# A change to a kernel

A Trainium2 kernel in raw Bass. Each change is traced through the code before it is run; then its result is given, and at the end why.

## The inputs

From the reference program:

~~~python
kernel_name = 'mk_decoder_postln_d1_seqx_r8_4ce92a'
~~~

The reference program's inputs, by name, type and shape:

~~~text
x: float32 [16, 64, 256]
ctx_512: float32 [16, 64, 64]
L0_attn_slope_rate: float32 [16, 1, 1]
L0_attn_w_qkv: float32 [256, 6144]
L0_attn_w_gate: float32 [256, 2048]
L0_attn_w_out: float32 [2048, 256]
L0_attn_rms_weight: float32 [2048]
L0_xattn_Wc: float32 [256, 256]
L0_xattn_bc: float32 [256]
L0_ffn_Wg: float32 [8, 256]
L0_ffn_w1: float32 [8, 704, 256]
L0_ffn_w3: float32 [8, 704, 256]
L0_ffn_w2: float32 [8, 256, 704]
~~~

## The kernel

This version passes the check below. Parts that the changes do not touch are left out, as marked.

~~~python
from contextlib import ExitStack
import concourse.bass as bass
import concourse.mybir as mybir
from concourse.alu_op_type import AluOpType as ALU
ACT = mybir.ActivationFunctionType
F32 = mybir.dt.float32
F32R = mybir.dt.float32r
I32 = mybir.dt.int32
U32 = mybir.dt.uint32
AX_X = mybir.AxisListType.X
P = 128
BATCHES, SEQ, HID = 16, 64, 256
T = BATCHES * SEQ
KT = HID // P
TT = T // P
H, D = 16, 128
HALF = 512
TH = HALF // P
PAIRS = H // 2
STEPS = 2 * H
GROUPS, HD = 4, 16
XH = GROUPS * 4
CTX = GROUPS * HD
VW = 2 * HD + 2
ROWS = 32
NR = P // ROWS
E, INTER = 8, 704
ITILES = -(-INTER // P)
HB = INTER // 2
SLOTS = 3
# ... lines 31 to 36 stand in the diff
TABLE = MAX_TILES + 2
EPS_RMS = 1e-6
EPS_LN = 1e-5
def decoder_layer(nc, d):
    with ExitStack() as ctx:
        def sb(name, shape, dt=F32):
            return ctx.enter_context(nc.sbuf_tensor(name, shape, dt))
        def psum(name):
            return ctx.enter_context(nc.psum_tensor(name, [P, 512], F32))
        def sem(name):
            return ctx.enter_context(nc.semaphore(name))
        acc = sb("acc", [P, TT, HID])
# ... lines 49 to 52 left out
        before = sb("before", [P, P])
        mhalf = sb("mhalf", [P, TT])
        eps_ln = sb("eps_ln", [P, 1])
        off1 = sb("off1", [P, TT])
        off2 = sb("off2", [P, TT])
# ... lines 58 to 64 stand in the diff
            wf_h.append(split_sb(f"wf_h{i}", F32R))
            wf_l.append(split_sb(f"wf_l{i}", F32R))
        splits.close()
        x1T = [sb(f"x1T_{i}", [P, KT, P]) for i in range(2)]
        prob = [sb(f"prob{i}", [P, XH, SEQ]) for i in range(2)]
        probT = [sb(f"probT{i}", [P, 4, P]) for i in range(2)]
        xoT = sb("xoT", [P, KT, P])
        x2T = sb("x2T", [P, KT, P])
# ... lines 73 to 78 stand in the diff
        wg = sb("wg", [P, KT, E])
        bc = sb("bc", [P, HID])
# ... lines 81 to 88 stand in the diff
        ms = sb("ms", [P, TT])
# ... lines 90 to 101 stand in the diff
        lower = sb("lower", [P, TT])
        upper = sb("upper", [P, TT])
        ratio = sb("ratio", [P, TT])
# ... lines 105 to 109 left out
        tiles_of = sb("tiles_of", [P, E])
# ... lines 111 to 124 left out
        free_at = sb("free_at", [P, E], I32)
        seen = sb("seen", [P, 3])
        steps = sb("steps", [P, 2], I32)
# ... lines 128 to 137 stand in the diff
        ctx_rows = early("ctx_rows", [P, BATCHES, CTX])
        x_raw = early("x_raw", [P, KT, T])
        xh = early("xh", [P, KT, T], F32R)
        xl = early("xl", [P, KT, T], F32R)
        wa_raw = [early(f"w{a}_raw", [P, KT, 3, D]) for a in range(2)]
        wv_raw = early("wv_raw", [P, KT, 2, D])
# ... lines 144 to 161 left out
        o_sq = [early(f"o_sq{i}", [P, HALF]) for i in range(2)]
        sq_acc = early("sq_acc", [P, T])
# ... lines 164 to 171 left out
        y_rows = [sb(f"y_rows{i}", [P, HID]) for i in range(2)]
# ... lines 173 to 180 left out
        ps_s, ps_o, ps_y0, ps_y1 = (psum(n) for n in ("ps_s", "ps_o", "ps_y0", "ps_y1"))
# ... lines 182 to 196 left out
        s_zero = sem("sums_zeroed")
        s_hi = sem("hi_made")
        s_wasp = [sem(f"w{a}_split") for a in range(2)]
        s_wvsp = sem("wv_split")
        s_wosp = sem("wo_split")
        s_pq, s_pk, s_pg, s_pv = sem("q_projected"), sem("k_projected"), sem("g_projected"), sem("v_projected")
        s_q, s_k, s_g, s_v = sem("q_ready"), sem("k_ready"), sem("g_ready"), sem("v_ready")
        s_s, s_p, s_o, s_go, s_sq = sem("scores_done"), sem("p_ready"), sem("o_done"), sem("go_ready"), sem("o_squared")
        s_sqa = sem("squares_added")
# ... lines 206 to 211 left out
        s_zt, s_xz, s_rc = sem("zero_tile"), sem("x_sorted_zeroed"), sem("routing_constants")
        s_xr, s_yz = sem("x_rows_loaded"), sem("y_sorted_zeroed")
        s_kz, s_vz = sem("k_zeroed"), sem("v_zeroed")
        s_kl, s_cl, s_wl = sem("k_loaded"), sem("ctx_loaded"), sem("cross_weights_loaded")
        s_va = sem("v_arranged")
# ... lines 217 to 230 left out
        s_slots, s_scat, s_ordered = sem("slots_ready"), sem("rows_scattered"), sem("slots_ordered")
# ... lines 232 to 235 left out
        s_ew = sem("expert_weights_loaded")
        s_wf = [sem(f"chunk_loaded{i}") for i in range(2)]
        s_wfh, s_wfl = sem("chunk_high_made"), sem("chunk_low_made")
        s_sth, s_stl = [[sem(f"chunk_{n}_stored{i}") for i in range(2)] for n in ("high", "low")]
# ... lines 240 to 248 left out
        s_yst = [sem(f"y_stored{i}") for i in range(2)]
# ... lines 250 to 279 left out
        def one(t, i):
            return t[0:1, i:i + 1] if isinstance(i, int) else t[0:1, bass.ds(i, 1)]
        @block.sync
        def _(sp):
            def load_wa(i, a):
                sp.dma_start(wa_raw[a][:, :, :, :], d["wa"][2 * i + a]).then_inc(s_wa[a], 16)
            def load_wv(i):
# ... lines 287 to 328 stand in the diff
                             ).then_inc(s_x[c], 16)
                if c == 0:
                    load_wa(0, 0)
                    load_wv(0)
# ... lines 333 to 382 stand in the diff
            for e in range(SLOTS):
                load_expert(e)
            sp.wait_ge(s_tab, 1)
            for e in range(SLOTS, E):
                free = sp.value_load(free_at[0:1, e - SLOTS:e - SLOTS + 1], min_val=1, max_val=MAX_TILES + 1)
                sp.wait_ge(s_yd, free)
                load_expert(e)
            for t0, t1 in ((0, TT // 2), (TT // 2, TT - 2), (TT - 2, TT)):
                sp.wait_ge(s_x3, t1)
                sp.dma_start(d["out"].rearrange("(t p) n -> p t n", p=P)[:, t0:t1, :],
                             acc[:, t0:t1, :]).then_inc(s_out, 16)
            sp.wait_ge(s_out, 48)
        @block.scalar
        def _(act):
            act.dma_start(slope[:, :], d["slope"].to_broadcast([P, H])).then_inc(s_slope, 16)
# ... lines 398 to 411 left out
            def high(s):
                a, c = s // 2, s % 2
                nc.scalar.activation(go_h[a][:, c * HALF:(c + 1) * HALF], go[s % 2][:, :], ACT.Copy).then_inc(s_gh, 1)
            def step(it, s, first):
                n = 4 * it + s
                par = s % 2
                act.wait_ge(s_pq, n + 1)
                if not (first and s < 2):
                    act.wait_ge(s_s, n - 1)
                nc.scalar.activation(qT[par][:, :], ps_q[:, :], ACT.Silu).then_inc(s_q, 1)
                if s < 2:
                    values(4 * it + 2 * s, s, 0, not first, it)
                act.wait_ge(s_pk, n + 1)
                nc.scalar.activation(kT[par][:, :], ps_k[:, :], ACT.Silu).then_inc(s_k, 1)
                if s < 2:
                    values(4 * it + 2 * s + 1, s, 1, False, it)
                if not (first and s == 0):
                    act.wait_ge(s_go, n)
                    if not (first and s < 3):
                        act.wait_ge(s_sqa, n - 2)
                    nc.scalar.activation(o_sq[1 - par][:, :], ps_o[:, :], ACT.Square).then_inc(s_sq, 1)
# ... lines 433 to 445 stand in the diff
                rows = slice(hh * SEQ, (hh + 1) * SEQ)
# ... lines 447 to 459 stand in the diff
                ins = nc.scalar.activation(heads, heads, ACT.Exp)
                if f == 1:
                    ins.then_inc(s_pe, 1)
# ... lines 463 to 468 left out
            for p in CROSS_STEPS:
# ... lines 470 to 492 left out
                if has(p + 3):
# ... lines 494 to 496 left out
                    nc.scalar.activation(x1T[(p + 3) % 2][:, :, :].rearrange("p k t -> p (k t)"),
                                         ps_o[:, 0:HID], ACT.Copy, scale=HD ** -0.5).then_inc(s_x1T, 1)
                if has(p - 1):
                    act.wait_ge(s_x2t, p)
                    if p >= 2:
# ... lines 502 to 508 stand in the diff
            def row_at(i):
                return act.value_load(one(row, i), min_val=0, max_val=E * T - P)
            first_rows = [row_at(i) for i in range(2)]
# ... lines 512 to 514 left out
            act.wait_ge(s_dif, 1)
            nc.scalar.activation(ratio[:, :], ratio[:, :], ACT.Exp).then_inc(s_rexp, 1)
            def expert_stage(i, par, h, t, y):
# ... lines 518 to 525 stand in the diff
                if h:
                    for c in range(2):
                        act.wait_ge(s_h[c], i + 1)
# ... lines 529 to 532 left out
                if t:
                    act.wait_ge(s_tt, i + 2)
                    if later(i, 1):
                        act.wait_ge(s_h[1], i)
                    nc.scalar.activation(xt_h[nxt][:, :, :].rearrange("p k t -> p (k t)"), ps_x1[:, 0:HID], ACT.Copy
# ... lines 538 to 544 stand in the diff
                        act.wait_ge(s_yd, i)
                    nc.scalar.activation(hidT_h[par][:, 0:4, :].rearrange("p k t -> p (k t)"), ps_s[:, :], ACT.Copy
                                         ).then_inc(s_hTh[0], 1)
                    nc.scalar.activation(hidT_h[par][:, 4:6, :].rearrange("p k t -> p (k t)"), ps_o[:, 0:2 * P],
# ... lines 549 to 551 left out
        def _(pool):
# ... lines 553 to 556 left out
            nc.gpsimd.affine_select(out=visible[:, :], in_=visible[:, :], compare_op=ALU.is_ge, fill=0.0,
                                    base=0, pattern=[[1, P]], channel_multiplier=-1).then_inc(s_vis, 1)
            pool.wait_ge(s_vis, 2)
            nc.gpsimd.memset(visible[0:SEQ, SEQ:P], 0.0).then_inc(s_vis, 1)
            pool.wait_ge(s_dist, 1)
            pool.wait_ge(s_vis, 3)
            nc.gpsimd.tensor_tensor(dist[:, :], dist[:, :], visible[:, :], ALU.mult).then_inc(s_dist, 1)
            nc.gpsimd.memset(zero[:, :], 0.0).then_inc(s_zt, 1)
# ... lines 565 to 574 left out
            nc.gpsimd.memset(eps_ln[:, :], EPS_LN).then_inc(s_const, 1)
            pool.wait_ge(s_cm, 2)
            nc.gpsimd.affine_select(out=ident[:, :], in_=ident[:, :], compare_op=ALU.not_equal, fill=1.0,
# ... lines 578 to 601 stand in the diff
                    pool.wait_ge(eps_ready, count)
                nc.gpsimd.tensor_tensor(out, var, mhalf[:, 0:out.shape[1]], ALU.pow).then_inc(done, 1)
            pool.wait_ge(s_const, 4)
            pool.wait_ge(s_ms, 1)
            for ts in (slice(0, 1), slice(1, TT)):
                inv_root(rms_r[:, ts], ms[:, ts], None, s_rms, 1, None)
            pool.wait_ge(s_wl, 48)
            def scatter(q):
                pool.wait_ge(s_pos, 2 * q + 2)
# ... lines 611 to 617 stand in the diff
                        in_=x2[:, q, :], in_offset=None).then_inc(s_scat, 16)
            def root_and_offset(q, mv, rs, off, eps_and_root, done):
                inv_root(rs[:, q:q + 1], mv[:, q, 1:2], eps_and_root, eps_and_root, 2 * q + 1, eps_ln[:, :])
                pool.wait_ge(eps_and_root, 2 * q + 2)
                nc.gpsimd.tensor_scalar(off[:, q:q + 1], mv[:, q, 0:1], rs[:, q:q + 1], -1.0, ALU.mult, ALU.mult
                                        ).then_inc(done, 1)
            for p in CROSS_STEPS:
                if has(p + 3):
                    q = p + 3
                    pool.wait_ge(s_x1, q + 1)
                    nc.gpsimd.tensor_tensor(acc[:, q, :], x_rows[:, q, :], bc[:, :], ALU.add).then_inc(s_x1b, 1)
# ... lines 629 to 642 left out
            def stored(counts, nth):
                n = [pool.value_load(counts[0:1, par:par + 1], min_val=0, max_val=16 * MAX_TILES)
                     for par in range(2)]
                for par in range(2):
                    pool.wait_ge(s_yst[par], n[par])
                nc.gpsimd.tensor_tensor(seen[:, nth - 1:nth], ones[:, 0:1], ones[:, 0:1], ALU.add).then_inc(s_seen, 1)
                pool.wait_ge(s_seen, nth)
            pool.wait_ge(s_tab, 1)
            nc.gpsimd.tensor_tensor(seen[:, 0:1], ones[:, 0:1], ones[:, 0:1], ALU.add).then_inc(s_seen, 1)
            pool.wait_ge(s_ordered, 1)
# ... lines 653 to 659 left out
            for half in range(2):
                ts = slice(half * TT // 2, (half + 1) * TT // 2)
                pool.wait_ge(s_c4, (half + 1) * TT // 2)
                inv_root(rs3[:, ts], mv3[:, ts, 1], s_e3, s_r3, half + 1, eps_ln[:, :].to_broadcast([P, TT // 2]))
        @block.vector
        def _(dve):
# ... lines 666 to 668 left out
            nc.vector.tensor_tensor(decay[:, :, :], dist[:, None, :].to_broadcast([P, H, P]),
                                    slope[:, :, None].to_broadcast([P, H, P]), ALU.mult).then_inc(s_arg, 1)
# ... lines 671 to 691 left out
            nc.vector.tensor_tensor(wa_l[0][:, :, :, :], wa_raw[0][:, :, :, :], wa_h[0][:, :, :, :],
                                    ALU.subtract).then_inc(s_wasp[0], 1)
            dve.wait_ge(s_ah, 2)
            nc.vector.tensor_tensor(wv_l[:, :, :], wv_raw[:, :, :, :].rearrange("p k a e -> p k (a e)"),
                                    wv_h[:, :, :], ALU.subtract).then_inc(s_wvsp, 1)
            split_x(1, 2)
            dve.wait_ge(s_exp, 1)
            nc.vector.tensor_tensor(decay[:, :, :], decay[:, :, :],
                                    visible[:, None, :].to_broadcast([P, H, P]), ALU.mult).then_inc(s_decay, 1)
            dve.wait_ge(s_small, 16)
            nc.vector.tensor_scalar(rms_w[:, :], rms_w[:, :], 0.5, None, ALU.mult).then_inc(s_half, 1)
            dve.wait_ge(s_half, 1)
            def mask(m, s, it_of, early):
# ... lines 705 to 712 left out
                nc.vector.tensor_tensor(pT[s % 2][:, :].rearrange("p (j i) -> p j i", j=TH),
                                        ps_s[:, :].rearrange("p (j i) -> p j i", j=TH),
                                        head.to_broadcast([P, TH, P]), ALU.mult).then_inc(s_p, 1)
            def gate(m, s):
                dve.wait_ge(s_o, m + 1)
                dve.wait_ge(s_g, m + 1)
                nc.vector.scalar_tensor_tensor(out=go[s % 2][:, :], in0=tg[s % 2][:, :],
                                               scalar=1.0, in1=ps_o[:, :], op0=ALU.add, op1=ALU.mult
                                               ).then_inc(s_go, 1)
            def low(m, s):
# ... lines 723 to 725 left out
                nc.vector.tensor_tensor(go_l[a][:, toks], go[s % 2][:, :], go_h[a][:, toks],
                                        ALU.subtract).then_inc(s_gl, 1)
            def add_out(i, c):
                for b in range(2):
                    dve.wait_ge(s_y[b], 2 * i + c + 1)
                    part = acc[:, TH * c + 2 * b:TH * c + 2 * b + 2, :].rearrange("p t n -> p (t n)")
                    nc.vector.tensor_tensor(part, part, ps_y[b][:, :], ALU.add).then_inc(s_ya[b], 1)
            def step(it, s, first):
                n = 4 * it + s
                last_it = it - 1 if s == 0 else it
                if not (first and s == 0):
                    mask(n - 1, (s - 1) % 4, last_it, first and s < 3)
                    if not (first and s == 1):
                        low(n - 2, (s - 2) % 4)
                if s == 0:
                    if not first:
                        dve.wait_ge(s_pg, n)
                    split_a(it, 1, 3 * it + 3)
                if not (first and s == 0):
                    if not first and s in (1, 2):
# ... lines 746 to 757 stand in the diff
                for a in range(2):
                    r = rms_w[:, 2 * it + a:2 * it + a + 1] if isinstance(it, int) \
                        else rms_w[:, bass.ds(2 * it + a, 1)]
                    nc.vector.tensor_scalar(wo_h[:, a, :], wo_raw[:, a, :], r, None, ALU.mult).then_inc(s_woh, 1)
                for a in range(2):
                    r = rms_w[:, 2 * it + a:2 * it + a + 1] if isinstance(it, int) \
                        else rms_w[:, bass.ds(2 * it + a, 1)]
                    dve.wait_ge(s_woh, 2 * it + a + 1)
                    ins = nc.vector.scalar_tensor_tensor(out=wo_l[:, a, :], in0=wo_raw[:, a, :], scalar=r,
                                                         in1=wo_h[:, a, :], op0=ALU.mult, op1=ALU.subtract)
                ins.then_inc(s_wosp, 1)
# ... lines 769 to 776 stand in the diff
                            split_a(it + 1, 0, 3 * it + 4)
# ... lines 778 to 809 stand in the diff
                    dve.wait_ge(s_pvx, p + 1)
                    got = ps_x[:, 0:XH // 2 * VW].rearrange("p (j c) -> p j c", c=VW)
# ... lines 812 to 819 stand in the diff
                    if p >= 1:
                        dve.wait_ge(s_xot, p)
                    tt(xo[:, :].rearrange("p (j h d) -> p j h d", h=2, d=HD),
                       got[:, :, 0:2 * HD].rearrange("p j (h d) -> p j h d", h=2),
                       prec[:, :].rearrange("p (j h) -> p j h", h=2)[:, :, :, None]
                       .to_broadcast([P, XH // 2, 2, HD]), ALU.mult).then_inc(s_xo, 1)
                if has(p - 3):
                    q = p - 3
                    dve.wait_ge(s_cnt, q + 1)
                    for k in range(2):
                        nc.vector.tensor_tensor_reduce(out=pos_of[:, q, k, :], in0=ps_x1[:, E:2 * E],
                                                       in1=pick[:, q, k, :], scale=1.0, scalar=0.0, op0=ALU.mult,
                                                       op1=ALU.add, accum_out=slot_f[:, q, k:k + 1]).then_inc(s_pos, 1)
                if has(p + 2):
# ... lines 834 to 843 left out
                    for f in range(2):
                        tt(prob[q % 2][:, 8 * f:8 * f + 8, :].rearrange("p (r h) t -> p r h t", r=NR),
                           sc_all[:, :, f * P:(f + 1) * P].rearrange("p r (h t) -> p r h t", h=2),
                           pmax[:, :].rearrange("p (r f h) -> p r f h", r=NR, f=2)[:, :, f, :, None]
                           .to_broadcast([P, NR, 2, SEQ]), ALU.subtract).then_inc(s_sub, 1)
                if has(p + 4):
# ... lines 850 to 852 left out
                    nc.vector.scalar_tensor_tensor(out=acc[:, q, :], in0=acc[:, q, :], scalar=rms_r[:, q:q + 1],
                                                   in1=x_rows[:, q, :], op0=ALU.mult, op1=ALU.add).then_inc(s_z1, 1)
                    dve.wait_ge(s_z1, q + 1)
                    nc.vector.bn_stats(st1[:, q, :], acc[:, q, :]).then_inc(s_b1, 1)
                    dve.wait_ge(s_b1, q + 1)
                    nc.vector.bn_aggr(mv1[:, q, :], st1[:, q, :]).then_inc(s_m1, 1)
                if has(p - 2):
                    q = p - 2
                    dve.wait_ge(s_rt, q + 1)
                    nc.vector.max(best[:, q, :], ps_x1[:, 0:E]).then_inc(s_sort, 1)
                    dve.wait_ge(s_sort, q + 1)
                    nc.vector.max_index(best_at[:, q, :], best[:, q, :], ps_x1[:, 0:E]).then_inc(s_at, 1)
                    dve.wait_ge(s_at, q + 1)
                    tt(pick[:, q, :, :], numbers[:, None, 0:E].to_broadcast([P, 2, E]),
                       best_at[:, q, 0:2, None].to_broadcast([P, 2, E]), ALU.is_equal).then_inc(s_pk2, 1)
                    dve.wait_ge(s_pk2, q + 1)
                    tt(sofar[:, q + 1, :, :], sofar[:, q, :, :], pick[:, q, :, :], ALU.add).then_inc(s_both, 1)
                if has(p):
# ... lines 871 to 876 left out
                    nc.vector.bn_stats(st2[:, p, :], z2[p % 2][:, :]).then_inc(s_b2, 1)
                    dve.wait_ge(s_b2, p + 1)
                    nc.vector.bn_aggr(mv2[:, p, :], st2[:, p, :]).then_inc(s_m2, 1)
            made = [0]
            def table_step(ins):
                made[0] += 1
                ins.then_inc(s_r, 1)
                dve.wait_ge(s_r, made[0])
# ... lines 885 to 898 left out
            end = src
# ... lines 900 to 912 left out
            ts1(steps[:, 1:2], parity_f[:, :], 1.0, None, ALU.add).then_inc(s_row, 1)
# ... lines 914 to 921 left out
            table_step(tred(pairs_f[:, 1:2], halves_of[:, 1, :], AX_X, ALU.add))
            ts1(stores_lo[:, 0:1], pairs_f[:, 1:2], 16.0, None, ALU.mult)
            tt(w_part[:, 0, 0:1], end[:, E - 2:E - 1], pairs_f[:, 1:2], ALU.subtract)
            table_step(tt(w_part[:, 1, 0:1], end[:, E - 1:E], pairs_f[:, 0:1], ALU.subtract))
            ts1(stores_lo[:, 1:2], w_part[:, 0, 0:1], 16.0, None, ALU.mult)
            ts1(stores_all[:, 0:1], pairs_f[:, 0:1], 16.0, None, ALU.mult)
# ... lines 928 to 935 stand in the diff
                ins.then_inc(s_w, 1)
                dve.wait_ge(s_w, steps_w[0])
            tt(ratio[:, :], best[:, :, 1], best[:, :, 0], ALU.subtract).then_inc(s_dif, 1)
# ... lines 939 to 954 left out
            def expert_stage(i, par, h, t, y):
                if h:
                    for c in range(2):
# ... lines 958 to 960 left out
                        tt(hid[:, c * HB:(c + 1) * HB], act_h[:, c * HB:(c + 1) * HB],
                           sc_all[:, 2 * c + 1, 0:HB], ALU.mult).then_inc(s_hm[c], 1)
                if t:
                    dve.wait_ge(s_tH, i + 2)
                    tt(xt_l[1 - par][:, :, :].rearrange("p k t -> p (k t)"), ps_x1[:, 0:HID],
                       xt_h[1 - par][:, :, :].rearrange("p k t -> p (k t)"), ALU.subtract).then_inc(s_tT, 1)
                if y:
                    dve.wait_ge(s_yd, i + 1)
                    if later(i, 3):
                        dve.wait_ge(s_yst[1 - par], 8 * (i - 1) if par else 8 * (i - 2))
                    nc.vector.tensor_copy(y_rows[1 - par][:, :], ps_x[:, 0:HID]).then_inc(s_yr, 1)
                if h:
                    for b, (bank, ks) in enumerate(((ps_s, slice(0, 4)), (ps_o, slice(4, 6)))):
                        dve.wait_ge(s_hTh[b], i + 1)
                        tt(hidT_l[par][:, ks, :].rearrange("p k t -> p (k t)"), bank[:, 0:(ks.stop - ks.start) * P],
                           hidT_h[par][:, ks, :].rearrange("p k t -> p (k t)"), ALU.subtract).then_inc(s_hT[b], 1)
            expert_steps(dve, expert_stage)
            for t in range(TT):
                dve.wait_ge(s_ga[t], 16)
                nc.vector.scalar_tensor_tensor(out=acc[:, t, :], in0=y_got[0][:, t, :], scalar=weight[0][:, t:t + 1],
                                               in1=x2[:, t, :], op0=ALU.mult, op1=ALU.add).then_inc(s_c1, 1)
            for t in range(TT):
                dve.wait_ge(s_ga[t], 32)
                dve.wait_ge(s_c1, t + 1)
                nc.vector.scalar_tensor_tensor(out=acc[:, t, :], in0=y_got[1][:, t, :], scalar=weight[1][:, t:t + 1],
                                               in1=acc[:, t, :], op0=ALU.mult, op1=ALU.add).then_inc(s_c2, 1)
# ... lines 987 to 996 left out
        def _(pe):
# ... lines 998 to 1018 left out
            def values(n_v, c, part):
# ... lines 1020 to 1022 left out
                for j in range(2):
                    t0 = c * HALF + (2 * part + j) * P
# ... lines 1025 to 1050 left out
            def out_product(i, c):
                pe.wait_ge(s_gl, 4 * i + 3 + c)
                pe.wait_ge(s_wosp, i + 1)
                for b in range(2):
                    if not (isinstance(i, int) and i == 0 and c == 0):
                        pe.wait_ge(s_ya[b], 2 * i + c)
                    for t in range(2):
                        t0 = (TH * c + 2 * b + t) * P
# ... lines 1059 to 1064 left out
            def step(it, s, first):
                n = 4 * it + s
                a, c = s // 2, s % 2
                lag, lag_s, lag_it = n - 1, (s - 1) % 4, (it - 1 if s == 0 else it)
                started = not (first and s == 0)
                if c == 0 and started:
                    pe.wait_ge(s_wasp[a], it + 1)
                if started:
                    pe.wait_ge(s_q, n)
                project(ps_q, a, 0, c, s_pq, not started)
                if s == 0:
                    pe.wait_ge(s_wvsp, it + 1)
                if s < 2:
                    values(4 * it + 2 * s, c, 0)
                if started:
                    scores(lag, 1 - s % 2)
                    pe.wait_ge(s_k, n)
                project(ps_k, a, 1, c, s_pk)
                if s < 2:
                    values(4 * it + 2 * s + 1, c, 1)
                if started:
                    attend(lag, lag_s, lag_it)
                    pe.wait_ge(s_g, n)
                project(ps_g, a, 2, c, s_pg)
                if s < 2 and not first:
                    out_product(it - 1, s)
# ... lines 1091 to 1102 left out
            pe.wait_ge(s_wl, 48)
            pe.wait_ge(s_const, 4)
            keep_busy(6, ps_q[:, 0:HID], ones[:, :], wc[:, 0, :])
            pe.wait_ge(s_sqa, STEPS)
# ... lines 1107 to 1110 left out
            pe.wait_ge(s_sq, STEPS)
            pe.wait_ge(s_ya[0], 2 * PAIRS)
            keep_busy(4, ps_s[:, 0:HID], ones[:, :], wc[:, 0, :])
            def turn(bank, src, done, n=KT):
                for k in range(n):
                    ins = nc.tensor.transpose(bank[:, k * P:(k + 1) * P], src(k), ident[:, :])
                ins.then_inc(done, 1)
            for p in CROSS_STEPS:
                if p < 0:
                    if p == CROSS_STEPS[0]:
                        pe.wait_ge(s_ya[1], 2 * PAIRS)
                    keep_busy(3, ps_x[:, 0:HID], ones[:, :], wc[:, 0, :])
# ... lines 1123 to 1128 stand in the diff
                        f, r = j // NR, j % NR
                        for b in range(2):
                            ins = mm(ps_x[b * SEQ:(b + 1) * SEQ, j * VW:(j + 1) * VW],
                                     probT[f][:, r, b * SEQ:(b + 1) * SEQ],
                                     v_all[:, 2 * p + b, 2 * f + r // 2, :], start=True, stop=True)
                    ins.then_inc(s_pvx, 1)
                if has(p + 2):
# ... lines 1136 to 1141 left out
                    for f in range(2):
                        for b in range(2):
                            for r in range(NR):
                                rows = slice(r * ROWS, (r + 1) * ROWS)
                                cols = slice(b * SEQ, (b + 1) * SEQ)
# ... lines 1147 to 1217 left out
            def expert_stage(i, par, h, t, y):
                nxt = 1 - par
# ... lines 1220 to 1234 left out
                if t:
                    pe.wait_ge(s_xt[nxt], 8 * (i + 3) if par else 8 * (i + 2))
# ... lines 1237 to 1265 left out
def kernel(**inputs):
# ... lines 1267 to 1274 left out
    arrays = {
# ... lines 1276 to 1281 left out
        "ctxT": f["ctx_512"].reshape(T, CTX).T,
        "wcT": f["L0_xattn_Wc"].T,
        "bc": f["L0_xattn_bc"].reshape(1, HID),
        "wgT": f["L0_ffn_Wg"].T,
        "wf": np.concatenate([
# ... lines 1287 to 1296 stand in the diff
        a = np.ascontiguousarray(a)
        sent[f"in_{name}"] = a
        d[name] = nc.dram_tensor(f"in_{name}", a.shape, mybir.dt.from_np(a.dtype), kind="ExternalInput").ap()
    d["out"] = nc.dram_tensor("out_x", (T, HID), F32, kind="ExternalOutput").ap()
# ... lines 1301 to 1303 left out
~~~

## The check

Each version is built for the chip and then run in the instruction-level simulator with its race detector on. The run must end, and the outputs must be finite and agree with the reference within bounds. A version can fail by a data race, a semaphore race, a deadlock, NaN or inf, wrong values, a read of memory that it has not written, or a refusal by the build. The simulator fills memory that was never written with NaN and refuses most reads of bytes that still belong to an earlier tile.

## Change 1, to the kernel above

~~~diff
--- before.py
+++ after.py
@@ -31,6 +31,9 @@
 W13 = KT * 2 * INTER
 WF = W13 + ITILES * HID
 PART = WF // 4
+SKEW = 2
+CHUNKS = STEPS - SKEW
+CHUNK = 1162
 HPAD = ITILES * P
 MIN_TILES = 2 * T // P
 MAX_TILES = MIN_TILES + E - 1
@@ -58,7 +61,7 @@
         x_rows = sb("x_rows", [P, TT, HID])
         splits = ExitStack()
         def split_sb(name, dt=F32):
-            return splits.enter_context(nc.sbuf_tensor(name, [P, PART], dt))
+            return splits.enter_context(nc.sbuf_tensor(name, [P, CHUNK], dt))
         wf_raw = [split_sb(f"wf_raw{i}") for i in range(2)]
         wf_h, wf_l = [], []
         for i in range(2):
@@ -73,6 +76,9 @@
         z2 = [sb(f"z2_{i}", [P, HID]) for i in range(2)]
         xo = sb("xo", [P, HID])
         x2 = sb("x2", [P, TT, HID])
+        st2 = sb("st2", [P, TT, 6])
+        mv2 = sb("mv2", [P, TT, 2])
+        best = sb("best", [P, TT, E])
         k_all = sb("k_all", [P, BATCHES, 2, P])
         v_all = sb("v_all", [P, BATCHES, GROUPS, VW])
         wc = sb("wc", [P, KT, HID])
@@ -81,8 +87,6 @@
         st1 = sb("st1", [P, TT, 6])
         mv1 = sb("mv1", [P, TT, 2])
         rs1 = sb("rs1", [P, TT])
-        st2 = sb("st2", [P, TT, 6])
-        mv2 = sb("mv2", [P, TT, 2])
         rs2 = sb("rs2", [P, TT])
         pmax = sb("pmax", [P, XH])
         prec = sb("prec", [P, XH])
@@ -90,12 +94,13 @@
         zero = sb("zero", [P, HID])
         numbers = sb("numbers", [P, TABLE])
         base = sb("base", [P, E])
-        best = sb("best", [P, TT, E])
         best_at = sb("best_at", [P, TT, E], U32)
         chosen = sb("chosen", [P, TT, 2])
         pick = sb("pick", [P, TT, 2, E])
         sofar = sb("sofar", [P, TT + 1, 2, E])
         slot_f = sb("slot_f", [P, TT, 2])
+        far = sb("far", [P, E])
+        hop_of = sb("hop_of", [P, TT, 2])
         pos_of = sb("pos_of", [P, TT, 2, E])
         slot_of = sb("slot_of", [P, TT, 2], U32)
         slot = [sb(f"slot{i}", [P, TT], U32) for i in range(2)]
@@ -128,10 +133,10 @@
         stores_lo = sb("stores_lo", [P, 2], I32)
         stores_all = sb("stores_all", [P, 2], I32)
         x_sorted = nc.dram_tensor("x_sorted", (E * T, HID), F32, kind="Internal").ap()
-        y_sorted = nc.dram_tensor("y_sorted", (E * T, HID), F32, kind="Internal").ap()
+        y_sorted = nc.dram_tensor("y_sorted", ((MAX_TILES + 1) * P, HID), F32, kind="Internal").ap()
         rms_r = sb("rms_r", [P, TT])
-        wf_hi = nc.dram_tensor("wf_hi", (E, P, WF), F32, kind="Internal").ap()
-        wf_lo = nc.dram_tensor("wf_lo", (E, P, WF), F32, kind="Internal").ap()
+        wf_hi = nc.dram_tensor("wf_hi", (P, CHUNKS * CHUNK), F32, kind="Internal").ap()
+        wf_lo = nc.dram_tensor("wf_lo", (P, CHUNKS * CHUNK), F32, kind="Internal").ap()
         region = ExitStack()
         def early(name, shape, dt=F32):
             return region.enter_context(nc.sbuf_tensor(name, shape, dt))
@@ -287,42 +292,77 @@
                 sp.dma_start(wv_raw[:, :, :, :], d["wv"][i]).then_inc(s_wv, 16)
             def load_wo(i):
                 sp.dma_start(wo_raw[:, :, :], d["wo"][i]).then_inc(s_wo, 16)
-            def load_chunk(i, s):
-                sp.dma_start(wf_raw[s % 2][:, :], d["wf"][i][:, s * PART:(s + 1) * PART]).then_inc(s_wf[s % 2], 16)
-            def store_chunk(i, s):
-                cols = slice(s * PART, (s + 1) * PART)
-                sp.wait_ge(s_wfh, 4 * i + s + 1)
-                sp.dma_start(wf_hi[i][:, cols], wf_h[s % 2][:, :].bitcast(F32)).then_inc(s_sth[s % 2], 16)
-                sp.wait_ge(s_wfl, 4 * i + s + 1)
-                sp.dma_start(wf_lo[i][:, cols], wf_l[s % 2][:, :].bitcast(F32)).then_inc(s_stl[s % 2], 16)
-            def fill(rows, done, i):
-                share = rows.rearrange("(c p t) n -> c p t n", c=PAIRS, p=P)
+            def load_chunk(c):
+                sp.dma_start(wf_raw[c % 2][:, :], d["wf"][:, c * CHUNK:(c + 1) * CHUNK]).then_inc(s_wf[c % 2], 16)
+            def store_high(c):
+                sp.wait_ge(s_wfh, c + 1)
+                sp.dma_start(wf_hi[:, c * CHUNK:(c + 1) * CHUNK], wf_h[c % 2][:, :].bitcast(F32)
+                             ).then_inc(s_sth[c % 2], 16)
+            def store_low(c):
+                sp.wait_ge(s_wfl, c + 1)
+                sp.dma_start(wf_lo[:, c * CHUNK:(c + 1) * CHUNK], wf_l[c % 2][:, :].bitcast(F32)
+                             ).then_inc(s_stl[c % 2], 16)
+            def fill_x(i):
+                share = x_sorted.rearrange("(c p t) n -> c p t n", c=PAIRS, p=P)
                 sp.dma_start(share[i, :, :, :],
-                             zero[:, None, :].to_broadcast([P, E * TT // PAIRS, HID])).then_inc(done, 16)
-            def pair_loads(i, next1, next2):
-                store_chunk(i, 0)
-                load_chunk(i, 2)
-                if next1:
+                             zero[:, None, :].to_broadcast([P, E * TT // PAIRS, HID])).then_inc(s_xz, 16)
+            def fill_y(t0, t1):
+                sp.dma_start(y_sorted.rearrange("(t p) n -> p t n", p=P)[:, t0:t1, :],
+                             zero[:, None, :].to_broadcast([P, t1 - t0, HID])).then_inc(s_yz, 16)
+            def cross_loads(n):
+                if n == 6:
+                    sp.dma_start(k_all[:, :, :, :].rearrange("p b f n -> p b (f n)"),
+                                 zero[:, None, :].to_broadcast([P, BATCHES, 2 * P])).then_inc(s_kz, 16)
+                    v_flat = v_all[:, :, :, :].rearrange("p b g n -> p (b g n)")
+                    sp.dma_start(v_flat.rearrange("p (c n) -> p c n", n=P),
+                                 zero[:, None, 0:P].to_broadcast([P, BATCHES * GROUPS * VW // P, P])
+                                 ).then_inc(s_vz, 16)
+                if n == 7:
+                    for hh in range(2):
+                        sp.dma_start(ctx_rows[hh * SEQ:(hh + 1) * SEQ, :, :],
+                                     d["ctx"].rearrange("(b t) d -> t b d", t=SEQ)).then_inc(s_cl, 16)
+                if 8 <= n < 16:
+                    r, hh = (n - 8) // 2, n % 2
+                    if n == 8:
+                        sp.wait_ge(s_kz, 16)
+                    for f in range(2):
+                        p0, g = r * ROWS + hh * HD, 2 * f + r // 2
+                        sp.dma_start(k_all[p0:p0 + HD, :, f, hh * SEQ:(hh + 1) * SEQ],
+                                     d["ctxT"][g * HD:(g + 1) * HD, :].rearrange("d (b t) -> d b t", t=SEQ)
+                                     ).then_inc(s_kl, 16)
+                if n == 16:
+                    sp.dma_start(x_rows[:, :, :], d["x"].rearrange("(t p) n -> p t n", p=P)).then_inc(s_xr, 16)
+                if n == 17:
+                    sp.dma_start(wc[:, :, :], d["wcT"].rearrange("(k p) n -> p k n", p=P)).then_inc(s_wl, 16)
+                    sp.dma_start(wg[:, :, :], d["wgT"].rearrange("(k p) n -> p k n", p=P)).then_inc(s_wl, 16)
+                    sp.dma_start(bc[:, :], d["bc"].to_broadcast([P, HID])).then_inc(s_wl, 16)
+            def step_loads(n):
+                i, s, c = n // 4, n % 4, n - SKEW
+                if s == 0:
+                    if i >= 1:
+                        sp.wait_ge(s_wosp, i)
+                        load_wo(i)
+                    if i + 1 < PAIRS:
+                        sp.wait_ge(s_wvsp, i + 1)
+                        load_wv(i + 1)
+                if s == 1 and i + 1 < PAIRS:
                     sp.wait_ge(s_wasp[1], i + 1)
                     load_wa(i + 1, 1)
-                fill(x_sorted, s_xz, i)
-                store_chunk(i, 1)
-                load_chunk(i, 3)
-                store_chunk(i, 2)
-                if next1:
-                    load_chunk(i + 1, 0)
-                if next2:
+                if s == 3 and i + 2 < PAIRS:
                     sp.wait_ge(s_wasp[0], i + 2)
                     load_wa(i + 2, 0)
-                    sp.wait_ge(s_wvsp, i + 2)
-                    load_wv(i + 2)
-                if next1:
-                    sp.wait_ge(s_wosp, i + 1)
-                    load_wo(i + 1)
-                fill(y_sorted, s_yz, i)
-                store_chunk(i, 3)
-                if next1:
-                    load_chunk(i + 1, 1)
+                if c >= 1:
+                    store_low(c - 1)
+                    if c + 1 < CHUNKS:
+                        load_chunk(c + 1)
+                cross_loads(n)
+                if n >= 16 and n % 2 == 0:
+                    fill_x((n - 16) // 2)
+                if n in (19, 23, 27):
+                    t0 = 2 * (n - 19)
+                    fill_y(t0, t0 + 8)
+                if c >= 0:
+                    store_high(c)
             for c in range(2):
                 sp.dma_start(x_raw[:, :, c * HALF:(c + 1) * HALF],
                              d["xT"].rearrange("(k p) t -> p k t", p=P)[:, :, c * HALF:(c + 1) * HALF]
@@ -333,50 +373,25 @@
                     load_wo(0)
                     load_wa(0, 1)
             sp.dma_start(rms_w[:, :], d["rms"]).then_inc(s_small, 16)
-            for hh in range(2):
-                sp.dma_start(ctx_rows[hh * SEQ:(hh + 1) * SEQ, :, :],
-                             d["ctx"].rearrange("(b t) d -> t b d", t=SEQ)).then_inc(s_cl, 16)
-            sp.wait_ge(s_zt, 1)
-            sp.dma_start(sq_acc[:, :].rearrange("p (c n) -> p c n", n=HID),
-                         zero[:, None, :].to_broadcast([P, T // HID, HID])).then_inc(s_zero, 16)
-            sp.dma_start(acc[:, :, :], zero[:, None, :].to_broadcast([P, TT, HID])).then_inc(s_zero, 16)
-            sp.dma_start(k_all[:, :, :, :].rearrange("p b f n -> p b (f n)"),
-                         zero[:, None, :].to_broadcast([P, BATCHES, 2 * P])).then_inc(s_kz, 16)
-            v_flat = v_all[:, :, :, :].rearrange("p b g n -> p (b g n)")
-            sp.dma_start(v_flat.rearrange("p (c n) -> p c n", n=P),
-                         zero[:, None, 0:P].to_broadcast([P, BATCHES * GROUPS * VW // P, P])).then_inc(s_vz, 16)
-            load_chunk(0, 0)
-            load_chunk(0, 1)
             sp.wait_ge(s_wasp[0], 1)
             load_wa(1, 0)
-            sp.wait_ge(s_wvsp, 1)
-            load_wv(1)
-            sp.dma_start(x_rows[:, :, :], d["x"].rearrange("(t p) n -> p t n", p=P)).then_inc(s_xr, 16)
-            sp.wait_ge(s_kz, 16)
-            for r in range(NR):
-                for hh in range(2):
-                    for f in range(2):
-                        p0, g = r * ROWS + hh * HD, 2 * f + r // 2
-                        sp.dma_start(k_all[p0:p0 + HD, :, f, hh * SEQ:(hh + 1) * SEQ],
-                                     d["ctxT"][g * HD:(g + 1) * HD, :].rearrange("d (b t) -> d b t", t=SEQ)
-                                     ).then_inc(s_kl, 16)
-            sp.dma_start(wc[:, :, :], d["wcT"].rearrange("(k p) n -> p k n", p=P)).then_inc(s_wl, 16)
-            sp.dma_start(wg[:, :, :], d["wgT"].rearrange("(k p) n -> p k n", p=P)).then_inc(s_wl, 16)
-            sp.dma_start(bc[:, :], d["bc"].to_broadcast([P, HID])).then_inc(s_wl, 16)
-            pair_loads(0, True, True)
-            with sp.Fori(1, PAIRS - 2) as i:
-                pair_loads(i, True, True)
-            pair_loads(PAIRS - 2, True, False)
-            pair_loads(PAIRS - 1, False, False)
+            load_chunk(0)
+            sp.wait_ge(s_zt, 1)
+            sp.dma_start(acc[:, :, :], zero[:, None, :].to_broadcast([P, TT, HID])).then_inc(s_zero, 16)
+            load_chunk(1)
+            for n in range(STEPS):
+                step_loads(n)
+            store_low(CHUNKS - 1)
             def load_expert(e):
                 for w, of in ((w_h, wf_hi), (w_l, wf_lo)):
                     for c in range(4):
                         cols = slice(c * PART, (c + 1) * PART)
-                        sp.dma_start(w[:, e % SLOTS, cols].bitcast(F32), of[e][:, cols]).then_inc(s_ew, 16)
+                        sp.dma_start(w[:, e % SLOTS, cols].bitcast(F32),
+                                     of[:, e * WF + c * PART:e * WF + (c + 1) * PART]).then_inc(s_ew, 16)
                 sp.wait_ge(s_ew, 128 * (e + 1))
             for b in range(2):
-                sp.wait_ge(s_sth[b], 16 * 2 * E)
-                sp.wait_ge(s_stl[b], 16 * 2 * E)
+                sp.wait_ge(s_sth[b], 16 * (CHUNKS // 2))
+                sp.wait_ge(s_stl[b], 16 * (CHUNKS // 2))
             sp.wait_ge(s_pms, 1)
             for b in range(2):
                 sp.wait_ge(s_y[b], 2 * PAIRS)
@@ -433,13 +448,23 @@
                     high((s - 1) % 4)
                 act.wait_ge(s_pg, n + 1)
                 nc.scalar.activation(tg[par][:, :], ps_g[:, :], ACT.Tanh, scale=0.5).then_inc(s_g, 1)
-                act.wait_ge(s_wf[par], 16 * (2 * it + s // 2 + 1))
-                if not (first and s < 2):
-                    act.wait_ge(s_sth[par], 16 * (2 * it + s // 2))
-                    act.wait_ge(s_wfl, n - 1)
+                if first and s < SKEW:
+                    return
+                done = 2 * it + (s - SKEW) // 2
+                act.wait_ge(s_wf[par], 16 * (done + 1))
+                if not first:
+                    act.wait_ge(s_sth[par], 16 * done)
+                    act.wait_ge(s_wfl, n - SKEW - 1)
                 nc.scalar.activation(wf_h[par][:, :], wf_raw[par][:, :], ACT.Copy).then_inc(s_wfh, 1)
             for s in range(4):
                 step(0, s, True)
+            with act.Fori(1, PAIRS) as it:
+                for s in range(4):
+                    step(it, s, False)
+            act.wait_ge(s_go, STEPS)
+            act.wait_ge(s_sqa, STEPS - 2)
+            nc.scalar.activation(o_sq[(STEPS - 1) % 2][:, :], ps_o[:, :], ACT.Square).then_inc(s_sq, 1)
+            high(3)
             act.wait_ge(s_vz, 18)
             act.wait_ge(s_cl, 32)
             for hh in range(2):
@@ -447,13 +472,6 @@
                 nc.scalar.activation(v_all[rows, :, :, hh * HD:(hh + 1) * HD],
                                      ctx_rows[rows, :, :].rearrange("p b (g d) -> p b g d", g=GROUPS),
                                      ACT.Copy).then_inc(s_va, 1)
-            with act.Fori(1, PAIRS) as it:
-                for s in range(4):
-                    step(it, s, False)
-            act.wait_ge(s_go, STEPS)
-            act.wait_ge(s_sqa, STEPS - 2)
-            nc.scalar.activation(o_sq[(STEPS - 1) % 2][:, :], ps_o[:, :], ACT.Square).then_inc(s_sq, 1)
-            high(3)
             def exponentials(q, f):
                 act.wait_ge(s_sub, 2 * q + f + 1)
                 heads = prob[q % 2][:, f * XH // 2:(f + 1) * XH // 2, :]
@@ -502,7 +520,7 @@
                         act.wait_ge(s_rt, p - 1)
                     nc.scalar.activation(x2T[:, :, :].rearrange("p k t -> p (k t)"),
                                          ps_s[:, 0:HID], ACT.Copy).then_inc(s_x2T, 1)
-            act.wait_ge(s_yz, 16 * PAIRS)
+            act.wait_ge(s_yz, 48)
             act.wait_ge(s_row, 1)
             def load_tile(r, par):
                 act.dma_start(xt_rows[par][:, :], x_sorted[bass.ds(r, P), :]).then_inc(s_xt[par], 16)
@@ -518,8 +536,6 @@
                 nxt = 1 - par
                 if h and t:
                     r = row_at(i + 2)
-                if y:
-                    r_y = row_at(i - 1)
                 if h and t:
                     act.wait_ge(s_tt, i + 1)
                     load_tile(r, par)
@@ -538,7 +554,7 @@
                                          ).then_inc(s_tH, 1)
                 if y:
                     act.wait_ge(s_yr, i)
-                    act.dma_start(y_sorted[bass.ds(r_y, P), :], y_rows[nxt][:, :]).then_inc(s_yst[nxt], 16)
+                    act.dma_start(y_sorted[bass.ds((i - 1) * P, P), :], y_rows[nxt][:, :]).then_inc(s_yst[nxt], 16)
                 if h:
                     act.wait_ge(s_ht, i + 1)
                     if later(i, 2):
@@ -578,24 +594,25 @@
                                     base=0, pattern=[[-1, P]], channel_multiplier=1).then_inc(s_const, 1)
             nc.gpsimd.affine_select(out=before[:, :], in_=ones[:, :], compare_op=ALU.is_gt, fill=0.0,
                                     base=0, pattern=[[1, P]], channel_multiplier=-1).then_inc(s_const, 1)
-            pool.wait_ge(s_vz, 16)
-            for hh in range(2):
-                nc.gpsimd.memset(v_all[hh * SEQ:(hh + 1) * SEQ, :, :, 2 * HD + hh:2 * HD + hh + 1], 1.0
-                                 ).then_inc(s_vz, 1)
-                pool.wait_ge(s_vz, 17 + hh)
-            pool.wait_ge(s_zero, 32)
             def add_squares(n, s):
                 c = s % 2
                 half = sq_acc[:, c * HALF:(c + 1) * HALF]
                 pool.wait_ge(s_sq, n + 1)
-                if not isinstance(n, int) or n >= 2:
-                    pool.wait_ge(s_sqa, n - 1)
+                if isinstance(n, int) and n < 2:
+                    nc.gpsimd.tensor_copy(half, o_sq[s % 2][:, :]).then_inc(s_sqa, 1)
+                    return
+                pool.wait_ge(s_sqa, n - 1)
                 nc.gpsimd.tensor_tensor(half, half, o_sq[s % 2][:, :], ALU.add).then_inc(s_sqa, 1)
             for s in range(4):
                 add_squares(s, s)
             with pool.Fori(1, PAIRS) as it:
                 for s in range(4):
                     add_squares(4 * it + s, s)
+            pool.wait_ge(s_vz, 16)
+            for hh in range(2):
+                nc.gpsimd.memset(v_all[hh * SEQ:(hh + 1) * SEQ, :, :, 2 * HD + hh:2 * HD + hh + 1], 1.0
+                                 ).then_inc(s_vz, 1)
+                pool.wait_ge(s_vz, 17 + hh)
             def inv_root(out, var, eps_ready, done, count, eps):
                 if eps is not None:
                     nc.gpsimd.tensor_tensor(var, var, eps, ALU.add).then_inc(eps_ready, 1)
@@ -611,7 +628,7 @@
                 nc.gpsimd.tensor_copy(slot_of[:, q, :], slot_f[:, q, :]).then_inc(s_slots, 1)
                 pool.wait_ge(s_slots, q + 1)
                 if q == 0:
-                    pool.wait_ge(s_xz, 128)
+                    pool.wait_ge(s_xz, 16 * PAIRS)
                 for k in range(2):
                     pool.indirect_dma_start(
                         out=x_sorted, out_offset=bass.IndirectOffsetOnAxis(ap=slot_of[:, q, k:k + 1], axis=0),
@@ -746,12 +763,16 @@
                         dve.wait_ge(s_y[1], 2 * it - 1 + s - 1)
                     gate(n - 1, (s - 1) % 4)
                 if s < 2 and not first:
+                    if isinstance(it, int) and it == 1 and s == 0:
+                        dve.wait_ge(s_zero, 16)
                     add_out(it - 1, s)
-            def chunk_low(s, it, early):
-                dve.wait_ge(s_wfh, 4 * it + s + 1)
-                if not early:
-                    dve.wait_ge(s_stl[s % 2], 16 * (2 * it + s // 2))
-                nc.vector.tensor_tensor(wf_l[s % 2][:, :], wf_raw[s % 2][:, :], wf_h[s % 2][:, :],
+            def chunk_low(it, s):
+                c, back = 4 * it + s - SKEW - 1, (s - SKEW - 1) // 2
+                par = (s - SKEW - 1) % 2
+                dve.wait_ge(s_wfh, c + 1)
+                if not isinstance(c, int) or c >= 2:
+                    dve.wait_ge(s_stl[par], 16 * (2 * it + back))
+                nc.vector.tensor_tensor(wf_l[par][:, :], wf_raw[par][:, :], wf_h[par][:, :],
                                         ALU.subtract).then_inc(s_wfl, 1)
             def scale_out(it):
                 dve.wait_ge(s_wo, 16 * it + 16)
@@ -769,8 +790,6 @@
             def pair(it, first, last):
                 for s in range(4):
                     step(it, s, first)
-                    if s == 0 and first:
-                        dve.wait_ge(s_zero, 32)
                     if s == 2:
                         if not last:
                             dve.wait_ge(s_pg, 4 * it + 2)
@@ -778,32 +797,32 @@
                     if s == 3 and not last:
                         dve.wait_ge(s_pv, 4 * it + 4)
                         split_v(it + 1, 3 * it + 5)
-                    if not (first and s == 0):
-                        chunk_low((s - 1) % 4, it - 1 if s == 0 else it, first and s < 3)
+                    if not (first and s <= SKEW):
+                        chunk_low(it, s)
                     if s == 3:
                         scale_out(it)
             pair(0, True, False)
-            with dve.Fori(1, PAIRS - 1) as it:
+            pair(1, False, False)
+            with dve.Fori(2, PAIRS - 1) as it:
                 pair(it, False, False)
             pair(PAIRS - 1, False, True)
             mask(STEPS - 1, 3, PAIRS - 1, False)
             low(STEPS - 2, 2)
             gate(STEPS - 1, 3)
             low(STEPS - 1, 3)
-            chunk_low(3, PAIRS - 1, False)
+            chunk_low(PAIRS, 0)
             add_out(PAIRS - 1, 0)
             dve.wait_ge(s_pms, 1)
             nc.vector.tensor_scalar(ms[:, :], ps_q[:, 0:TT], 1.0 / (H * D), EPS_RMS, ALU.mult, ALU.add
                                     ).then_inc(s_ms, 1)
             add_out(PAIRS - 1, 1)
             dve.wait_ge(s_xr, 16)
-            dve.wait_ge(s_va, 2)
             dve.wait_ge(s_kl, 16 * 16)
             dve.wait_ge(s_rms, 1)
             for b in range(2):
                 dve.wait_ge(s_ya[b], 2 * PAIRS)
-            dve.wait_ge(s_sth[0], 16 * 2 * E)
-            dve.wait_ge(s_stl[0], 16 * 2 * E)
+            dve.wait_ge(s_sth[0], 16 * (CHUNKS // 2))
+            dve.wait_ge(s_stl[0], 16 * (CHUNKS // 2))
             tt, tred = nc.vector.tensor_tensor, nc.vector.tensor_reduce
             for p in CROSS_STEPS:
                 if has(p):
@@ -812,8 +831,8 @@
                     if p >= 1:
                         dve.wait_ge(s_xo, p)
                     else:
-                        dve.wait_ge(s_sth[1], 16 * 2 * E)
-                        dve.wait_ge(s_stl[1], 16 * 2 * E)
+                        dve.wait_ge(s_sth[1], 16 * (CHUNKS // 2))
+                        dve.wait_ge(s_stl[1], 16 * (CHUNKS // 2))
                     nc.vector.reciprocal(prec[:, :].rearrange("p (j h) -> p j h", h=2), got[:, :, 2 * HD:VW]
                                          ).then_inc(s_pr, 1)
                     dve.wait_ge(s_pr, p + 1)
@@ -928,8 +947,15 @@
             ts1(stores_all[:, 1:2], w_part[:, 1, 0:1], 16.0, None, ALU.mult)
             ts1(free_at[:, :], end[:, :], 1.0, None, ALU.add).then_inc(s_tab, 1)
             dve.wait_ge(s_pos, 2 * TT)
-            tt(slot[0][:, :], slot_f[:, :, 0], slot_f[:, :, 1], ALU.min)
-            tt(slot[1][:, :], slot_f[:, :, 0], slot_f[:, :, 1], ALU.max).then_inc(s_ordered, 1)
+            table_step(tt(far[:, :], end[:, :], tiles_of[:, :], ALU.subtract))
+            table_step(nc.vector.scalar_tensor_tensor(out=far[:, :], in0=far[:, :], scalar=float(P), in1=base[:, :],
+                                                      op0=ALU.mult, op1=ALU.subtract))
+            table_step(tt(pos_of[:, :, :, :], pick[:, :, :, :],
+                          far[:, None, None, :].to_broadcast([P, TT, 2, E]), ALU.mult))
+            table_step(tred(hop_of[:, :, :], pos_of[:, :, :, :], AX_X, ALU.add))
+            table_step(tt(hop_of[:, :, :], slot_f[:, :, :], hop_of[:, :, :], ALU.add))
+            tt(slot[0][:, :], hop_of[:, :, 0], hop_of[:, :, 1], ALU.min)
+            tt(slot[1][:, :], hop_of[:, :, 0], hop_of[:, :, 1], ALU.max).then_inc(s_ordered, 1)
             steps_w = [0]
             def weight_step(ins):
                 steps_w[0] += 1
@@ -1123,6 +1149,8 @@
                 if has(p):
                     if p >= 1:
                         pe.wait_ge(s_z2, p)
+                    else:
+                        pe.wait_ge(s_va, 2)
                     for b in range(2):
                         pe.wait_ge(s_pT[b], p + 1)
                     for j in range(XH // 2):
@@ -1287,10 +1315,12 @@
             np.stack([f["L0_ffn_w1"], f["L0_ffn_w3"]], 1).reshape(E, 2 * INTER, KT, P).transpose(0, 3, 2, 1)
             .reshape(E, P, W13),
             np.pad(f["L0_ffn_w2"].transpose(0, 2, 1), ((0, 0), (0, HPAD - INTER), (0, 0)))
-            .reshape(E, ITILES, P, HID).transpose(0, 2, 1, 3).reshape(E, P, ITILES * HID)], axis=2),
+            .reshape(E, ITILES, P, HID).transpose(0, 2, 1, 3).reshape(E, P, ITILES * HID)], axis=2)
+        .transpose(1, 0, 2).reshape(P, E * WF),
         "rms": f["L0_attn_rms_weight"].reshape(H, D).T,
         "slope": f["L0_attn_slope_rate"].reshape(1, H),
     }
+    arrays["wf"] = np.pad(arrays["wf"], ((0, 0), (0, CHUNKS * CHUNK - E * WF)))
     nc = bacc.Bacc("TRN2", target_bir_lowering=False, num_devices=1)
     d, sent = {}, {}
     for name, a in arrays.items():
~~~

### Trace

1. The hunks, in order.
- Constants SKEW=2, CHUNKS=30, CHUNK=1162.
- Split buffers grow from PART to CHUNK. `st2`, `mv2`, `best` move to just after `x2`; `far`, `hop_of` are new.
- `y_sorted` shrinks to (MAX_TILES+1)*P rows. `wf_hi`/`wf_lo` become [P, CHUNKS*CHUNK].
- The SP queue is rewritten as unrolled `step_loads(n)`; the `sq_acc` zeroing goes; `load_expert` columns and final store counts change.
- ScalarE: the split is skewed, and the `v_all` arrangement moves after the whole loop. `s_yz` becomes 48; y stores go to tile i-1.
- GpSimd: first squares are copied; the ones memset of `v_all` moves after the squares.
- VectorE: `s_zero` wait moves, `chunk_low` is reindexed, pair 1 is unrolled, the `s_va` wait goes, and `hop_of` is computed.
- TensorE waits `s_va` at p=0. Host `wf` is transposed and padded.

2. Sizes. W13=2816, WF=4352, PART=1088. E*WF=34816 and CHUNKS*CHUNK=34860, so the pad is 44. The last expert slice ends at 34816, inside the array.

3. Does the larger split block reach `k_all`, now zeroed at n=6? The six buffers' data come to 6*1162*4=27888 bytes. Overlay: x1T 2048, prob 8192, probT 4096, xoT and x2T 2048, z2 2048, xo 1024, x2 8192, totalling 27648. Then st2 192, mv2 64, best 256 give 28160. `k_all` starts past them. Main stack growth is only `far` and `hop_of`, 96 bytes.

4. prob and probT lie in raw0, raw1, h0 and l0; VectorE first waits both parity-0 stores to 240. xo, x2, st2, mv2 and best reach h1/l1 and are written after the parity-1 waits. raw1's last VectorE reader, `chunk_low(PAIRS, 0)`, is covered by `dve.wait_ge(s_ya[b], 2 * PAIRS)`, whose last increments come from the `add_out` calls after it, and `s_wfh` covers ScalarE's read. Closed.

5. ScalarE split counts. n=2: chunk 0, done=0, wait `s_wf[0]`>=16. n=4: (s-2)//2=-1, done=1, waits are 32, `s_sth[0]`>=16, `s_wfl`>=1; these release chunk 0. n=31: chunk 29, done=14, `s_wf[1]`>=240, the fifteenth odd load. All match.

6. `chunk_low`. (0,3): c=0, no store wait. (1,0): c=1, parity 1, no wait. (1,1): c=2, back=-1, wait 16. (2,0): c=5, back=-2, wait 32, for stores 1 and 3. (8,0): c=29, wait 224, for fourteen earlier odd stores. Correct.

7. SP chunk flow. n=3: `store_low(0)` waits `s_wfl`>=1, then `load_chunk(2)` overwrites raw0. n=31: `store_low(28)`, `store_high(29)`; afterwards `store_low(29)`. Fifteen stores per parity give 240. Each buffer's previous store is waited for before a rewrite, so no two same-parity stores share their semaphore in flight.

8. Can SP deadlock? At n=3 it needs `s_wasp[0]`>=2, made by VectorE in pair 0 at s=2, from `load_wa(1,0)` before the steps. At n=4 it needs `s_wosp`>=1 and `s_wvsp`>=2, both made by the end of n=3. `load_wo(i)` issues at s=0, before `scale_out(i)` at s=3. ScalarE at n needs chunk n-2, loaded by SP at n-1 after `chunk_low` of chunk n-4 at step n-1. No cycle appears.

9. Cross loads. n=8..15 issue two K DMAs each, 16*16=256 as VectorE waits. `s_kz` is waited at n=8. V zeroing has 16*4*34/128=17 blocks. x fills at n=16,18,...,30 give 128. y fills at 19, 23, 27 cover tiles 0-8, 8-16, 16-24, giving 48 for 24 tiles.

10. Squares and `acc`. n=0 and n=1 copy both halves of `sq_acc` before any add, and an SBUF-to-SBUF copy is legal on GpSimd. `add_out(0,0)` runs in `pair(1,...)`, where `it` is an int, so its `s_zero`>=16 wait is emitted.

11. Slot translation. `far` = P*(end-tiles) - base, selected by `pick` and added to `slot_f`, gives P*start+offset, if `base` holds the expert's first row; its filling is left out. Each dependent step waits through `table_step`. `s_pos`>=16 precedes reuse of `pos_of`. Expert order is kept, so min/max still choose the same lower and higher experts. Tile i-1 agrees with this layout.

12. The moved V arrangement. ScalarE now reads `ctx_rows[rows, :, :]` after all 32 steps, the last `Square` and `high(3)`, behind `act.wait_ge(s_vz, 18)`. TensorE gets `pe.wait_ge(s_va, 2)` before its first P*V product, so readers of `v_all` are covered. What covers `ctx_rows` itself?

13. `ctx_rows` is the first tensor of `region`, 16*64*4=4096 bytes at the bottom of reusable space. SP's waits before `for e in range(SLOTS): load_expert(e)` are `s_sth`, `s_stl`, `s_pms` and `s_y`. None is `s_va`. Is one of them transitively after the copies?
- `s_wfh`/`s_wfl` come from the loop, before the copies.
- `s_pms` follows `s_sqa`=32, needing only the last Square. GpSimd's ones memsets come after it.
- `s_y` at 16 needs `s_gl`=32, hence `high(3)`, which is immediately ahead of the copies on ScalarE.
Every chain leaves ScalarE before the copies. Formerly the copies sat after step 3, so later ScalarE increments carried the order to SP.

14. Does the expert load land on `ctx_rows`? `w_h` and `w_l` span SLOTS*WF*4=52224 bytes each, and the early tensors share space with what follows `region`. The exact allocation in lines 164 to 171 and 173 to 180 is left out. The first early tensor would sit under the first late one, and `w_h` slot 0 is the natural occupant. In that case `sp.dma_start(w[:, e % SLOTS, cols]...)` writes bytes ScalarE may still read. The Trainium skill's overview page calls engines independent processors ordered only by semaphores; DMA latency is no order.

15. Weighing. Counts, parities, shapes, fills and slot arithmetic close. The remaining fault is the late `ctx_rows` read against the first expert-weight load, with no semaphore path from `s_va` to SP. Timing would probably leave values right, so a race report is the expected form. The doubt is the omitted allocation. The forecast is a data race.

Verdict before the run: it fails with a data race (chance of passing: 37 in 100).

### Result

The version passed the check.

## Why change 1 passed

A near version failed with a data race:

~~~text
RaceCondition: Single-core race (core 0)
WRITE(slot_f) without proper synchronization with prior op READ(slot_f) which is Pool instruction #129, but this WRITE is only synchronized with Pool instructions through #128.
Prior Instruction I-1402 :  PL TensorCopy wait:S[slot_found]>=12 out=[dt.uint32@slot_of_set+10:[[16, 128], [1, 2]]] in=[dt.float32@slot_f_set+10:[[16, 128], [1, 2]]]  update:S[slots_ready]++1
Current Instruction I-2301 : DVE TensorTensor wait:S[table_step]>=25 out=[dt.float32@slot_f_set:[[16, 128], [1, 16]]] in=[dt.float32@slot_f_set:[[16, 128], [1, 16]], dt.float32@hop_of_set:[[16, 128], [1, 16]]] op=AluOpType.add  update:S[table_step]++1
~~~

From that version to this one:

~~~diff
--- before.py
+++ after.py
@@ -954,7 +954,7 @@
                           far[:, None, None, :].to_broadcast([P, TT, 2, E]), ALU.mult))
             table_step(tred(hop_of[:, :, :], pos_of[:, :, :, :], AX_X, ALU.add))
-            table_step(tt(slot_f[:, :, :], slot_f[:, :, :], hop_of[:, :, :], ALU.add))
-            tt(slot[0][:, :], slot_f[:, :, 0], slot_f[:, :, 1], ALU.min)
-            tt(slot[1][:, :], slot_f[:, :, 0], slot_f[:, :, 1], ALU.max).then_inc(s_ordered, 1)
+            table_step(tt(hop_of[:, :, :], slot_f[:, :, :], hop_of[:, :, :], ALU.add))
+            tt(slot[0][:, :], hop_of[:, :, 0], hop_of[:, :, 1], ALU.min)
+            tt(slot[1][:, :], hop_of[:, :, 0], hop_of[:, :, 1], ALU.max).then_inc(s_ordered, 1)
             steps_w = [0]
             def weight_step(ins):
~~~

The tightest new access is the slot translation, which VectorE performs beside GpSimd. For each tile, GpSimd runs `nc.gpsimd.tensor_copy(slot_of[:, q, :], slot_f[:, q, :])` after `s_pos`. VectorE waits only `dve.wait_ge(s_pos, 2 * TT)`, which counts its own reductions. No printed wait in the translation is on `s_slots`, so nothing there shows that the copies are over.

The near version wrote `slot_f` in place. The message names the pair: I-1402, waiting for 12, hence q=5 since 2*5+2=12, reads elements 10 and 11. I-2301 writes all 16. VectorE was ordered only through Pool #128, while the reader is #129.

Here `table_step(tt(hop_of[:, :, :], slot_f[:, :, :], hop_of[:, :, :], ALU.add))` writes a tensor that only VectorE uses in the printed lines. Both engines merely read `slot_f`, and these two reads of it need no order. The scatter keeps the old `x_sorted` rows, while the `min` and `max` read the dense rows in `hop_of`.

The deciding rule comes from the message: a write must be synchronized with every earlier read of the same bytes on another engine. The Trainium skill's overview page also says that engines synchronize only through semaphores. Neither version was run on a chip.

The trace in hindsight. Steps 13 and 14 carried the wrong forecast. The missing path from `s_va` to SP is a fair reading of the printed waits, but this race, a DMA write against a read of `ctx_rows`, also needs overlapping bytes. Step 14 called `w_h` slot 0 the "natural occupant" of `ctx_rows` without any printed allocation. The pass reports no such race; whether the addresses differ or an order exists cannot be told from the printed code. Step 15 then ranked this guess above the closed checks, although step 14 had stated the doubt.

Step 11 checked the arithmetic and the `table_step` chain, but never asked who else touches `slot_f`. The printed `tensor_copy(slot_of[:, q, :], slot_f[:, q, :])` on GpSimd, set beside the output name `hop_of`, would have shown both the risk and its closure. The counts recomputed in steps 3, 5, 6 and 9 hold, and the six split buffers end below `k_all`.

To carry over. When an added step reworks a value that another engine also reads, list those readers and check whether the step writes in place or into its own tensor; its own producer semaphore does not cover them. An overlay race needs the overlapping bytes shown as well as the missing wait.
